# A change to a kernel

A Trainium2 kernel in raw Bass. Each change is traced through the code before it is run; then its result is given, and at the end why.

## The inputs

From the reference program:

~~~python
kernel_name = 'mk_adaln_ffn_d4_seqx_r4_2f38bd'
~~~

The reference program's inputs, by name, type and shape:

~~~text
x: float32 [32, 64, 1024]
cond_128: float32 [32, 128]
fside_S_0: float32 [64]
L0_cond_W0: float32 [128, 128]
L0_cond_b0: float32 [128]
L0_cond_W1: float32 [128, 128]
L0_cond_b1: float32 [128]
L0_cond_W2: float32 [128, 8]
L0_cond_b2: float32 [8]
L0_cond_weight: float32 [8, 64, 64, 1]
L0_cond_bias_k: float32 [8, 64]
L0_ffn_route_w: float32 [8, 1024]
L0_ffn_A: float32 [8, 16, 1024]
L0_ffn_Bw: float32 [8, 1024, 16]
L1_cond_weight: float32 [64, 16, 9]
L1_cond_c_weight: float32 [64, 128]
L1_ffn_weight: float32 [1024, 1024]
L1_ffn_bias: float32 [1024]
L2_cond_weight: float32 [64, 16, 9]
L2_cond_c_weight: float32 [64, 128]
L2_ffn_base_w: float32 [1024, 1024]
L2_ffn_base_b: float32 [1024]
L2_ffn_A: float32 [64, 1024]
L2_ffn_B: float32 [16, 1024, 64]
L2_ffn_router_w: float32 [16, 1024]
L3_cond_W0: float32 [128, 128]
L3_cond_b0: float32 [128]
L3_cond_W1: float32 [128, 128]
L3_cond_b1: float32 [128]
L3_cond_W2: float32 [128, 8]
L3_cond_b2: float32 [8]
L3_cond_weight: float32 [8, 64, 64, 1]
L3_cond_bias_k: float32 [8, 64]
L3_ffn_gate_w: float32 [1024, 8]
L3_ffn_up_w: float32 [1024, 2048]
L3_ffn_down_w: float32 [2048, 1024]
L3_ffn_fc1_w: float32 [1024, 512]
L3_ffn_fc2_w: float32 [512, 1024]
L3_ffn_expert_w: float32 [512, 512]
L3_ffn_ln_gamma: float32 [1024]
L3_ffn_ln_beta: float32 [1024]
~~~

## The kernel

This version passes the check below. Parts that the changes do not touch are left out, as marked.

~~~python
from contextlib import ExitStack
import concourse.bass as bass
from concourse import mybir
F32 = mybir.dt.float32
F32R = mybir.dt.float32r
ALU = mybir.AluOpType
ACT = mybir.ActivationFunctionType
AX = mybir.AxisListType
P = 128
BATCH, CH, D = 32, 64, 1024
NT = BATCH * CH // P
KC = D // P
HALF = D // 2
# ... lines 14 to 17 left out
GI = CH // GROUPS
# ... lines 19 to 38 left out
LAST = 224096
def slot(n):
    return 165824 + 4 * D * n
# ... lines 42 to 45 left out
def place(nc, origin, name, at, shape, dt=F32):
# ... lines 47 to 50 left out
class Scope:
# ... lines 52 to 55 left out
    def split(self, name, shape):
        return self.sb(name + "_hi", shape, F32R), self.sb(name + "_lo", shape, F32R)
# ... lines 58 to 62 left out
    def sems(self, names):
        return [self.semaphore(n) for n in names.split()]
    def slot_sems(self, name, slots=2):
        return [self.semaphore(f"{name}{i}") for i in range(slots)]
# ... lines 67 to 101 left out
    at = split_small(dve, order, at + 3, both, n, high, low)
# ... lines 103 to 131 left out
    def at(name, address, shape, dt=F32):
        return place(nc, UPPER, name, address, shape, dt)
# ... lines 134 to 152 left out
def phase_first(nc, K, A, SC):
    with ExitStack() as ctx:
        s_ = Scope(nc, ctx)
        buf = first_buffers(nc)
        pack, rows, agg, bk, h0, h1, lg, ex, att, m2, z, rz, attT, ctx12, bias3, scb, den, quo, scb127, tmp, xT, hp, h, wh, whT, small = [
# ... lines 158 to 172 left out
        po = s_.banks("po", 2)
# ... lines 174 to 181 left out
        stored_ctx, stored_bias, stored_agg, kept, mats_loaded = K["setup_stored"]
# ... lines 183 to 459 left out
        def _(dve):
# ... lines 461 to 520 left out
            for s in range(NT + LAG0):
# ... lines 522 to 555 left out
                if 0 <= s - 1 < NT:
                    slot = x[:, s - 1, :]
# ... lines 558 to 563 left out
def conv_windows(pe, out, taps, x, xs, b):
    rows = out.rearrange("k (p c) -> k p c", p=KC)
    for g in range(GROUPS):
        cols = rows[:, :, g * GI:(g + 1) * GI]
# ... lines 568 to 570 left out
def load_windows(sp, dram, t, dst, sem, parts=range(KC)):
# ... lines 572 to 574 left out
def shift_windows(act, xs, x, sem):
    act.copy(xs[0:CH, :, 0:P - 1], x[0:CH, :, 1:P]).then_inc(sem, 1)
    act.copy(xs[CH:P, :, 1:P], x[CH:P, :, 0:P - 1]).then_inc(sem, 1)
# ... lines 578 to 611 left out
    names["g_out"] = s_.sb("latent_out", [P, 2, NLAT * P])
# ... lines 613 to 622 left out
    names["cols"] = [s_.sb(n, [P, KC]) for n in ("col_max", "col_keep", "col_shift")]
# ... lines 624 to 629 left out
def phase_l1(nc, K, A, SC, s_, buf, ahead):
# ... lines 631 to 637 left out
    x1_loaded, x2_stored, y2_stored = [s_.slot_sems(n) for n in ("l1_x1_loaded", "x2_stored", "y2_stored")]
    X_loaded = s_.slot_sems("X2_loaded", 3)
    (bias_loaded, base_loaded, kept, mag_made, peaked, turned, quoted, spread, scaled, rounded, z_hi, z_lo, f_mm, xb, x2_part, x2_made,
     Xs_made, conv_done, y2_made, base_rounded, base_rest, g_mm, g_out) = s_.sems(
# ... lines 642 to 679 left out
    def sync(sp):
        sp.dma_start(bias[:], A["L1_ffn_bias"].partition_broadcast(P)).then_inc(bias_loaded, 16)
        sp.wait_ge(g_mm, 4)
# ... lines 683 to 710 left out
    def gpsimd(pool):
# ... lines 712 to 714 left out
        for s in range(NT):
# ... lines 716 to 720 left out
            if 0 <= k < KC:
                pool.wait_ge(base_rounded, k + 1)
                pool.wait_ge(z_lo, KC + k + 1)
                pool.tensor_tensor(base_lo[:, k, :], stage[:], base_hi[:, k, :].bitcast(F32), ALU.subtract).then_inc(base_rest, 1)
    def scalar(act):
        def high(t):
# ... lines 727 to 729 left out
            act.copy(z[t][0][:], y[:, t, :, :]).then_inc(z_hi, 1)
# ... lines 731 to 738 left out
        def latent_out(n):
            act.wait_ge(g_mm, n + 1)
            if n >= 2:
                act.wait_ge(g_stored[n % 2], 16 * (n // 2))
            act.copy(gout[:, n % 2, :], pg[n % 2][:]).then_inc(g_out, 1)
            act.wait_ge(g_out, n + 1)
# ... lines 745 to 757 left out
        for s in range(NT):
# ... lines 759 to 783 left out
            if 0 <= k < KC:
                act.wait_ge(base_loaded, 16 * (k + 1))
                act.wait_ge(z_lo, k + 1)
                act.copy(base_hi[:, k, :], stage[:]).then_inc(base_rounded, 1)
# ... lines 788 to 796 left out
    def vector(dve):
# ... lines 798 to 830 left out
        def round_(t0, n):
            dve.wait_ge(scaled, t0 + n)
            for p in range(KC):
                part = y[:, t0:t0 + n, p, :]
                dve.tensor_scalar(part, part, shift[:, p:p + 1], shift[:, p:p + 1], ALU.add, ALU.subtract).then_inc(rounded, 1)
        def low(t):
# ... lines 837 to 840 left out
            dve.tensor_tensor(z[t][1][:], y[:, t, :, :], z[t][0][:].bitcast(F32), ALU.subtract).then_inc(z_lo, 1)
        def add(t, h):
            half = slice(h * HALF, (h + 1) * HALF)
            if h == 0:
                dve.wait_ge(xb, t + 1)
                if t == 1:
                    dve.wait_ge(g_mm, 6)
# ... lines 848 to 920 left out
    def tensor(pe):
# ... lines 922 to 944 left out
        def latent(a, b):
            for unit in range(a, b):
                n, l = unit // NLAT, unit % NLAT
                k = LATENT[n]
                chunk, at = [(K["fcA"], 0), (K["fcB"], 4), (K["fcC"], 6)][0 if k < 4 else 1 if k < 6 else 2]
                if unit == 0:
                    pe.wait_ge(K["fc_loaded"], 16 * 4)
                if l == 0 and n >= 2:
                    pe.wait_ge(g_out, n - 1)
                last = pe.matmul(pg[n % 2][:], chunk[:, l, (k - at) * P:(k - at + 1) * P], K["exp"][:, l, :],
                                 start=l == 0, stop=l == NLAT - 1)
                if l == NLAT - 1:
                    last.then_inc(g_mm, 1)
# ... lines 958 to 962 left out
        for s in range(NT):
# ... lines 964 to 990 left out
            if s > LAG:
                if s == LAG + 1:
                    pe.wait_ge(g_out, KC)
# ... lines 994 to 1002 left out
def l2_buffers(nc, s_):
    def at(name, address, shape, dt=F32):
        return place(nc, UPPER, name, address, shape, dt)
# ... lines 1006 to 1031 left out
    assert free <= slot(13), free
    names["compare"] = at("route_compare", slot(9) + 8 * NT * RW, [P, 48, E2])
    names["prod"] = at("route_prod", slot(9) + 8 * NT * RW + 4 * NT * E2, [P, 2, NT, E2])
# ... lines 1035 to 1039 left out
    assert free <= LAST, free
    names["expert_of"], names["ids"] = at("expert_of", 223168, [P, 48], I32), at("pair_ids", 223360, [P, 48], I32)
    names["half_tmp"] = at("l2_B_half", slot(13), [P, D], F32R)
    names["rT"] = [both(f"pair_rT{i}", (LAST, TABLES)[i], [P, HALF], 4 * HALF) for i in range(2)]
    names["eo"] = [at(f"expert_out{i}", slot(9 + i), [P, D]) for i in range(4)]
# ... lines 1045 to 1052 stand in the diff
def l3_low_buffers(nc):
    names, free = {}, LOWER
    names["dn"], names["hid"] = [[], []], []
    for v in range(2):
        for i in range(2):
            names["dn"][v].append([place(nc, LOWER, f"down{v}{i}_{part}", free + 4 * D * n, [P, D], F32R)
                                   for n, part in enumerate(("hi", "lo"))])
            free += 8 * D
    for v in range(2):
        names["hid"].append([place(nc, LOWER, f"hid{v}_{part}", free + 8 * D * n, [P, 2, NT // 2 * P], F32R)
                             for n, part in enumerate(("hi", "lo"))])
        free += 16 * D
    return names
def l3_buffers(nc, s_):
    def at(name, address, shape, dt=F32):
        return place(nc, UPPER, name, address, shape, dt)
    names = {}
    names["up"] = [[at(f"up{i}_{part}", address + 4 * D * n, [P, D], F32R) for n, part in enumerate(("hi", "lo"))]
                   for i, address in enumerate((149440, slot(2)))]
    names["raw"] = [at("raw0", 157632, [P, D]), at("raw1", slot(4), [P, D])]
    names["scratch"] = at("scratch", TABLES, [P, D])
    names["x3b"], names["act_f"] = at("l3_x3b", slot(0), [P, 2, D]), at("hidden", slot(5), [P, 2, HALF])
    names["acc"] = at("acc", slot(6), [P, NT // 2, D])
# ... lines 1076 to 1084 left out
    names["pu"] = s_.ctx.enter_context(nc.psum_tensor("pu", [P, 4 * HALF], F32))
    names["pd"] = [s_.banks(f"pd{v}_", 2) for v in range(2)]
    return names
# ... lines 1088 to 1095 stand in the diff
    base = K["l2_base"]
    mats_src = SC["mats"][1].rearrange("(t b) (i o) -> t b i o", b=2, i=CH)
    bias3_rows = SC["bias3"].rearrange("b o -> (b o)")
    ranks = tr[1]
    po = [po[0:2], po[2:4]]
# ... lines 1101 to 1117 stand in the diff
        return min(4, NEXP - 4 * g)
    def load_war(act):
        act.dma_start(war[:], A["l2_war"]).then_inc(war_loaded, 16)
    def load_first_y2(act):
        for c in range(2):
            act.dma_start(y2[:, chunk(c)], tile_of(SC["y2T"], 0)[:, chunk(c)]).then_inc(y_loaded[c], 16)
    def first_y2_high(act):
        for c in range(2):
            act.wait_ge(y_loaded[c], 16)
            act.copy(y2s[0][:, chunk(c)], y2[:, chunk(c)]).then_inc(y2_hi, 1)
    def first_y2_low(pool):
        for c in range(2):
            pool.wait_ge(y2_hi, c + 1)
            pool.tensor_tensor(y2s[1][:, chunk(c)], y2[:, chunk(c)], y2s[0][:, chunk(c)].bitcast(F32), ALU.subtract).then_inc(y2_lo, 1)
# ... lines 1132 to 1150 left out
    def router_out(act, t):
# ... lines 1152 to 1156 left out
        act.copy(lg[:, t, :], ea[t % 2][:, R2:R2 + E2]).then_inc(routed_out, 1)
        act.copy(res[:, t, :], ea[t % 2][:, 0:R2]).then_inc(routed_out, 1)
    def all_expert_rows(eng):
        for b, sem in enumerate(eo_stored):
            eng.wait_ge(sem, 16 * len(range(b, NEXP, 4)))
    def mixed_tiles(s):
        return (2 * s - 2, 2 * s - 1) if s else ()
    def sync(sp):
        def x3_in(t):
            if t >= 4:
                sp.wait_ge(x3_loaded[t % 4], 16 * (t // 4))
            sp.dma_start(x3[t][:], tile_of(SC["x2"], t)).then_inc(x3_loaded[t % 4], 16)
        def x3_again(t):
            old = X3_BEFORE[t]
            sp.wait_ge(x3b_stored[old % 4], 16 * (old // 4 + 1))
            sp.wait_ge(y_mm, 2 * (old + 1))
            x3_in(t)
        def y2_in(t, c):
            sp.wait_ge(prior["y2_stored"][t % 2], 16 * (t // 2 + 1))
            sp.wait_ge(y2_lo, 2 * (t - 1) + c + 1)
            sp.dma_start(y2[:, chunk(c)], tile_of(SC["y2T"], t)[:, chunk(c)]).then_inc(y_loaded[c], 16)
        def B_in(q):
            sp.dma_start(B_raw[:, 2 * q:2 * q + 2, :], A["l2_B"][:, 2 * q:2 * q + 2, :]).then_inc(B_loaded[q // 2], 16)
        def rows_in(g):
            if g >= 3:
                sp.wait_ge(twice, g - 2)
                sp.wait_ge(row_ids, g - 2)
            sp.dma_start(G[:, g % 3, 0:rows_of(g), :], SC["pairs"][4 * g * P:(4 * g + rows_of(g)) * P, :].rearrange(
                "(n p) c -> p n c", p=P)).then_inc(G_loaded[g % 3], 16)
        def deltas_in(t):
            if t >= 2:
                sp.wait_ge(x3_made, t - 1)
            for j in range(2):
                rows = (j * NT + t) * P
                sp.dma_start(d[t % 2][j][:], SC["eo"][rows:rows + P, :]).then_inc(d_loaded[t % 2], 16)
# ... lines 1192 to 1243 left out
        sp.wait_ge(tr_mm, NGRP)
        x3_in(7)
        sp.wait_ge(twice, NGRP)
        sp.wait_ge(row_ids, NGRP)
# ... lines 1248 to 1267 left out
    def gpsimd(pool):
# ... lines 1269 to 1283 left out
        for i in range(NEXP):
            if i % 4 == 0:
                pool.wait_ge(row_ids, i // 4 + 1)
            pool.wait_ge(eo_act, i + 1)
            pool.wait_ge(eo_dve, i + 1)
            pool.indirect_dma_start(SC["eo"], bass.IndirectOffsetOnAxis(ap=ids[:, i:i + 1], axis=0), eo[i % 4][:], None,
                                    bounds_check=PAIRS - 1, oob_is_err=False).then_inc(eo_stored[i % 4], 16)
        for s in range(9):
            for t in mixed_tiles(s):
# ... lines 1293 to 1307 stand in the diff
            act.wait_ge(base_mm, 2 * (t - 1) + c + 1)
            act.copy(y2s[0][:, chunk(c)], y2[:, chunk(c)]).then_inc(y2_hi, 1)
        def B_split(e):
# ... lines 1311 to 1316 left out
            act.copy(half_tmp[R2:P, :], B_raw[R2:P, e, :]).then_inc(B_half, 1)
            act.copy(B[0:R2, e, :], B_raw[0:R2, e, :]).then_inc(B_top, 1)
        def pair_rows_twice(g):
            n = rows_of(g)
            act.wait_ge(G_loaded[g % 3], 16 * (g // 3 + 1))
            if g >= 2:
                act.wait_ge(tr_mm, g - 1)
            act.copy(Gd[:, g % 2, 0:n, :, :], G[:, g % 3, 0:n, 0:R2].unsqueeze(2).to_broadcast([P, n, 2, R2])).then_inc(twice, 1)
        def r_high(g):
            n = rows_of(g) * P
            act.wait_ge(tr_mm, g + 1)
            if g >= 2:
                act.wait_ge(eo_mm, 8 * (g - 1))
            act.copy(rT[g % 2][0][:, 0:n], tr[g % 2][:, 0:n]).then_inc(r_hi, 1)
        def expert_out(i):
            act.wait_ge(eo_mm, 2 * i + 1)
            if i >= 4:
                act.wait_ge(eo_stored[i % 4], 16 * (i // 4))
            act.copy(eo[i % 4][:, 0:HALF], out_banks[i % 2][0][:]).then_inc(eo_act, 1)
        def mats_in(t):
            if t >= 2:
                act.wait_ge(y_mm, 2 * (t - 1))
                act.wait_ge(y3_made, 2 * (t - 1))
            for b in range(2):
                part = slice(b * CH, (b + 1) * CH)
                act.dma_start(mats[part, t % 2, part], mats_src[t, b, :, :]).then_inc(mats_loaded[t % 2], 16)
            act.dma_start(bias3[:, t % 2, :], bias3_rows[t * P:(t + 1) * P].partition_broadcast(P)).then_inc(bias3_loaded[t % 2], 16)
        act.wait_ge(K["l2_loaded"], 16)
        act.copy(K["gate_s"][:, :, 0, :], K["gate"][:]).then_inc(gate_hi, 1)
        act.copy(K["ones_r"][:], K["ones"][:]).then_inc(ones_cut, 1)
# ... lines 1347 to 1350 left out
        act.copy(brow[:], brow_raw[:]).then_inc(bias_hi, 1)
# ... lines 1352 to 1380 left out
        act.wait_ge(eo_mm, 2 * NEXP)
        act.wait_ge(mats_zeroed, 1)
        mats_in(0)
        mats_in(1)
        for s in range(9):
            if 8 + s < NT:
# ... lines 1387 to 1403 stand in the diff
        first["up_hi"](act, 0)
        act.wait_ge(x3b_stored[1], 16 * 3)
        act.wait_ge(x3b_stored[2], 16 * 3)
        act.wait_ge(y_mm, 2 * 11)
        first["up_hi"](act, 1)
    def vector(dve):
        def y2_low(t, c):
            dve.wait_ge(y2_hi, 2 * t + c + 1)
            dve.tensor_tensor(y2s[1][:, chunk(c)], y2[:, chunk(c)], y2s[0][:, chunk(c)].bitcast(F32), ALU.subtract).then_inc(y2_lo, 1)
        def base_out(t):
            dve.wait_ge(x3_loaded[t % 4], 16 * (t // 4 + 1))
            dve.wait_ge(base_mm, 2 * (t + 1))
            if t == NT - 1:
                dve.wait_ge(x3_made, NT)
            for h in range(2):
                dve.tensor_tensor(x3[t][:, chunk(h)], po[t % 2][h][:], x3[t][:, chunk(h)], ALU.add).then_inc(x3p_made, 1)
        def B_low(e):
            dve.wait_ge(B_half, e + 1)
            dve.tensor_tensor(B[R2:P, e, :], B_raw[R2:P, e, :], half_tmp[R2:P, :].bitcast(F32), ALU.subtract).then_inc(B_rest, 1)
# ... lines 1423 to 1426 left out
        def choose():
# ... lines 1428 to 1432 left out
            dve.tensor_tensor(ex[:], lg[:], spread(m[:]), ALU.subtract).then_inc(route, 1)
# ... lines 1434 to 1445 left out
            dve.tensor_tensor(e2[:], m2[:], m[:], ALU.subtract).then_inc(route, 1)
# ... lines 1447 to 1455 left out
        def weigh():
# ... lines 1457 to 1469 left out
            for j in range(2):
                part = slice(j * NT, (j + 1) * NT)
                dve.tensor_tensor(val[:, part, 0:R2], res[:], w[:, part].unsqueeze(2).to_broadcast([P, NT, R2]), ALU.mult).then_inc(route, 1)
            dve.wait_ge(route, R1B)
        def rank():
# ... lines 1475 to 1479 left out
            dve.tensor_scalar(tiles[:, own], tiles[:, own], ROUND, ROUND, ALU.add, ALU.subtract).then_inc(route, 1)
# ... lines 1481 to 1489 left out
            dve.tensor_tensor(tiles[:, pad], scan2[:, own], tiles[:, own], ALU.subtract).then_inc(route, 1)
# ... lines 1491 to 1509 left out
        def row_numbers(g):
            n = rows_of(g)
            dve.wait_ge(G_loaded[g % 3], 16 * (g // 3 + 1))
            dve.tensor_copy(ids[:, 4 * g:4 * g + n], G[:, g % 3, 0:n, R2]).then_inc(row_ids, 1)
        def r_low(g):
            n = rows_of(g) * P
            dve.wait_ge(r_hi, g + 1)
            dve.tensor_tensor(rT[g % 2][1][:, 0:n], tr[g % 2][:, 0:n], rT[g % 2][0][:, 0:n].bitcast(F32), ALU.subtract).then_inc(r_lo, 1)
        def expert_out(i):
            dve.wait_ge(eo_mm, 2 * i + 2)
            if i >= 4:
                dve.wait_ge(eo_stored[i % 4], 16 * (i // 4))
            dve.tensor_copy(eo[i % 4][:, HALF:D], out_banks[i % 2][1][:]).then_inc(eo_dve, 1)
        def add_deltas(t):
            dve.wait_ge(d_loaded[t % 2], 32 * (t // 2 + 1))
# ... lines 1525 to 1528 left out
            dve.tensor_tensor(x3[t][:], x3[t][:], d[t % 2][0][:], ALU.add).then_inc(d_first, 1)
            dve.wait_ge(d_first, t + 1)
# ... lines 1531 to 1554 stand in the diff
        dve.wait_ge(gate_lo, 1)
        dve.tensor_tensor(K["gate"][0:2 * EG, 0, :], K["ident"][0:2 * EG, 0:EG], K["ident"][0:2 * EG, EG:2 * EG], ALU.add).then_inc(gate_lo, 1)
        dve.wait_ge(gate_lo, 2)
        prior["conv_out"](dve, NT - 2)
        dve.wait_ge(bias_hi, 1)
        dve.tensor_tensor(brow[BR - 1:BR, :], bias_tmp[BR - 1:BR, :], brow[BR - 1:BR, :].bitcast(F32), ALU.subtract).then_inc(bias_lo, 1)
# ... lines 1561 to 1580 left out
        dve.memset(mats[:], 0.0).then_inc(mats_zeroed, 1)
# ... lines 1582 to 1597 left out
        for s in range(9):
            for t in mixed_tiles(s):
                add_deltas(t)
            if 8 + s < NT:
                y2_low(8 + s, 0)
                y2_low(8 + s, 1)
            base_out(7 + s)
# ... lines 1605 to 1611 stand in the diff
            return split_product(pe, po[t % 2][h][:], [v[:, k * P:(k + 1) * P] for v in y2s],
                                 [v[:, k, chunk(h)] for v in base], k == 0, False)
        def base_start(t, c):
            if c == 0:
                if t >= 2:
                    pe.wait_ge(x3p_made, 2 * (t - 1))
                elif t == 1:
# ... lines 1619 to 1622 left out
                if t == 7:
                    pe.wait_ge(eo_act, NEXP - 1)
                    pe.wait_ge(eo_dve, NEXP - 1)
# ... lines 1626 to 1650 left out
        def turn_rows(g):
            pe.wait_ge(twice, g + 1)
            if g >= 2:
                pe.wait_ge(r_lo, g - 1)
# ... lines 1655 to 1658 left out
            last.then_inc(tr_mm, 1)
        def expert_tile(i):
            g, n = i // 4, i % 4
            if n == 0:
                pe.wait_ge(r_lo, g + 1)
            if i >= 2:
                pe.wait_ge(eo_act, i - 1)
                pe.wait_ge(eo_dve, i - 1)
            at = pe.value_load(expert_of[0:1, i:i + 1], min_val=0, max_val=(E2 - 1) * D)
            for h in range(2):
# ... lines 1669 to 1671 left out
                last.then_inc(eo_mm, 1)
        def mix(t):
            pe.wait_ge(x3_made, t + 1)
            pe.wait_ge(x3p_made, 2 * (t + 1))
            pe.wait_ge(mats_loaded[t % 2], 32 * (t // 2 + 1))
            if t >= 2:
                pe.wait_ge(y3_made, 2 * (t - 1))
            else:
                pe.wait_ge(eo_act, NEXP)
                pe.wait_ge(eo_dve, NEXP)
            for h in range(2):
# ... lines 1683 to 1685 left out
                last.then_inc(y_mm, 1)
# ... lines 1687 to 1723 left out
    return dict(sync=sync, gpsimd=gpsimd, scalar=scalar, vector=vector, tensor=tensor, y_ready=y_ready, y3_stored=y3_stored,
                x3b_stored=x3b_stored, x3p_made=x3p_made, y3_made=y3_made,
                ahead=dict(war=load_war, y2_load=load_first_y2, y2_high=first_y2_high, y2_low=first_y2_low, tables=make_tables,
                           router=router, router_out=router_out, r_mm=r_mm))
def split_product(pe, out, lhs, rhs, first, last):
    pairs = [(0, 0)] + [(0, 1)] * (len(rhs) > 1) + [(1, 0)] * (len(lhs) > 1)
    for n, (a, b) in enumerate(pairs):
        mm = pe.matmul(out, lhs[a], rhs[b], start=first and n == 0, stop=last and n == len(pairs) - 1)
    return mm
def phase_l3(nc, K, A, SC, out, s_, buf, prior):
    HT = NT // 2
    TOK = HT * P
    NB = TOK // HALF
    dn, hid, scratch, logits, top, gate_sum, sums, up, raw, acc, x3b, act_f, gamma, pu_all, pd = [buf[n] for n in (
        "dn hid scratch logits top gate_sum sums up raw acc x3b act_f gamma pu pd").split()]
    nmean, ssq, root, inv = buf["rows"]
    y, y_raw, gate, eps = K["y"], K["y_raw"], K["gate_s"], buf["eps"]
    y_ready, y3_stored, x3b_stored, x3p_made, y3_made = [prior[n] for n in (
        "y_ready y3_stored x3b_stored x3p_made y3_made").split()]
    gT = scratch[0:2 * EG, :]
    pu = [pu_all[:, q * HALF:(q + 1) * HALF] for q in range(2 * NB)]
    up_loaded, y_loaded, beta_added = s_.slot_sems("up_loaded"), s_.slot_sems("y3_loaded"), s_.slot_sems("beta_added")
    x3b_loaded, out_stored = K["x3b_loaded"], K["out_stored"]
# ... lines 1747 to 1754 stand in the diff
    ORDER = [0, 2, 1, 3]
    def first_raw(sp, i):
        sp.dma_start(raw[i][:], tile_of(A["up"], i)).then_inc(up_loaded[i], 16)
    def mixed_stored(eng):
# ... lines 1759 to 1765 stand in the diff
    def first_up_lo(dve, i):
        dve.wait_ge(up_hi, i + 1)
        dve.tensor_tensor(up[i][1][:], raw[i][:], up[i][0][:].bitcast(F32), ALU.subtract).then_inc(up_lo, 1)
    def prime(pe):
# ... lines 1770 to 1772 left out
        pe.sem_inc(dn_mm, 2 * HT)
        pe.sem_inc(added, 4)
    def steps(body):
        def fori(eng):
            for half in range(2):
# ... lines 1778 to 1780 left out
                with eng.Fori(0, (HPAIR - 2) // 2) as i:
# ... lines 1782 to 1787 left out
    def sync(sp):
# ... lines 1789 to 1796 left out
                sp.wait_ge(up_lo, 2 * g + i + 1)
                sp.dma_start(raw[i][:], tile_of(downs, c + i)).then_inc(dn_loaded[u][i], 16)
        for half in range(2):
# ... lines 1800 to 1806 stand in the diff
                    pair(NPAIR * half + 2 + 2 * n + r, 2 + 2 * n + r, r, False)
            for j in range(HPAIR, NPAIR):
                pair(NPAIR * half + j, j, j % 2, True)
# ... lines 1810 to 1821 stand in the diff
            for T in range(HT * half, HT * (half + 1)):
                pool.dma_start(tile_of(SC["x3b"], T), A["L3_ffn_ln_beta"].partition_broadcast(P), accum_op=ALU.add).then_inc(beta_added[half], 16)
        def body(g, u, use, half, front, back, lat=False, lat_back=False, first=False, end=False):
            if end and front:
                load_y(g)
            if end:
                for t in range(HT):
                    T = HT * (half - 1) + t
                    pool.wait_ge(out_made, T + 1)
                    pool.dma_start(tile_of(out, T), acc[:, t, :]).then_inc(out_stored, 16)
            if front:
                for i in range(2):
                    pool.wait_ge(dn_hi, 2 * g + i + 1)
                    pool.tensor_tensor(dn[u][i][1][:], raw[i][:], dn[u][i][0][:].bitcast(F32), ALU.subtract).then_inc(dn_lo, 1)
# ... lines 1836 to 1839 left out
    def scalar(act):
        def up_part(g, i):
            act.wait_ge(up_loaded[i], 16 * (g + 1))
            act.wait_ge(up_mm, Q * g + (ORDER.index(NB * i + NB - 1 if i else 1) + 1 if isinstance(g, int) and g == 1 else NB * (i + 1)))
            act.copy(up[i][0][:], raw[i][:]).then_inc(up_hi, 1)
        def dn_part(u, use, i):
            act.wait_ge(dn_loaded[u][i], 16 * use)
            act.copy(dn[u][i][0][:], raw[i][:]).then_inc(dn_hi, 1)
        def load(T):
# ... lines 1849 to 1856 stand in the diff
                act.activation(pu_all[:, 0:D], acc[:, T % HT, :], ACT.Square, bias=nmean[:, T:T + 1],
                               accum_out=ssq[:, T:T + 1]).then_inc(ssq_made, 1)
                act.wait_ge(ssq_made, T + 1)
                act.activation(root[:, T:T + 1], ssq[:, T:T + 1], ACT.Sqrt, bias=eps[:, 0:1], scale=1.0 / D).then_inc(rooted, 1)
                if 0 < T % HT < HT - 1:
                    act.wait_ge(out_made, T)
                    load(T + 1)
        def body(g, u, use, half, front, back, lat=False, lat_back=False, first=False, end=False):
            if end:
                if half == 1:
                    mixed_stored(act)
# ... lines 1868 to 1874 stand in the diff
            if opening:
                act.wait_ge(x3b_stored[0], 16 * 4)
                act.wait_ge(y3_made, 2 * NT)
            def turn_gate(n):
                act.wait_ge(g_mm, NB * half + n + 1)
                if end:
                    act.wait_ge(out_made, HT * half)
                act.copy(gT[:, n * HALF:(n + 1) * HALF], pd[n][0][0:2 * EG, :]).then_inc(gT_made, 1)
# ... lines 1883 to 1885 left out
            for k, q in enumerate(ORDER if opening else range(Q)):
                i, cols = q // NB, slice((q % NB) * HALF, (q % NB + 1) * HALF)
# ... lines 1888 to 1890 left out
                if k == 0:
                    act.wait_ge(dn_mm, HT * (g + 2 if end else g + 1))
                if lat:
                    act.copy(hid[u][0][:, i, cols], pu[q]).then_inc(h_hi, 1)
                else:
# ... lines 1896 to 1901 left out
                    act.copy(hid[u][0][:, i, cols], act_f[:, k % 2, :]).then_inc(h_hi, 1)
# ... lines 1903 to 1911 left out
    def vector(dve):
        def up_rest(g, i):
            dve.wait_ge(up_hi, 2 * g + i + 1)
            dve.tensor_tensor(up[i][1][:], raw[i][:], up[i][0][:].bitcast(F32), ALU.subtract).then_inc(up_lo, 1)
        first_up_lo(dve, 1)
        def add(g, t, half, lat_back, first, end):
            dve.wait_ge(dn_mm, HT * g + 2 * (t + 1) if end else HT * (g + 1) + t + 1)
            T = HT * half + t
            for h in range(2):
                part, bank = acc[:, t, h * HALF:(h + 1) * HALF], pd[t % 2][h][:]
# ... lines 1922 to 1927 left out
                else:
                    last = dve.tensor_tensor(part, bank, part, ALU.add)
                last.then_inc(added, 2 if end else 1)
        def centre(T):
# ... lines 1932 to 1936 left out
            dve.scalar_tensor_tensor(out=scratch[:], in0=acc[:, T % HT, :], scalar=nmean[:, T:T + 1], in1=gamma[:],
                                     op0=ALU.add, op1=ALU.mult).then_inc(weighed, 1)
        def finish(T):
# ... lines 1940 to 1943 left out
            dve.wait_ge(x3b_loaded[T % 2], 16 * (T // 2 + 1))
            dve.scalar_tensor_tensor(out=acc[:, T % HT, :], in0=scratch[:], scalar=inv[:, T:T + 1], in1=x3b[:, T % 2, :],
                                     op0=ALU.mult, op1=ALU.add).then_inc(out_made, 1)
# ... lines 1947 to 1953 stand in the diff
                dve.max(out=top[:, t, :], in_=logits[:, t * EG:(t + 1) * EG]).then_inc(topped, 1)
            dve.wait_ge(topped, HT * (half + 1))
# ... lines 1956 to 1963 stand in the diff
                        finish(T - 1)
                    add(g, t, half - 1, lat_back, first, end)
                    dve.wait_ge(added, 2 * HT * (g - 2) + 4 * (t + 2))
                    dve.tensor_scalar(nmean[:, T:T + 1], sums[:, T, 0:1], sums[:, T, 1:2], -1.0 / D,
                                      ALU.add, ALU.mult).then_inc(centred, 1)
# ... lines 1969 to 1974 stand in the diff
            elif first:
                mixed_stored(dve)
            opening = isinstance(g, int) and g == 0
            for k, q in enumerate(ORDER if opening else range(Q)):
                if front:
                    i, cols = q // NB, slice((q % NB) * HALF, (q % NB + 1) * HALF)
                    dve.wait_ge(h_hi, Q * g + k + 1)
                    dve.tensor_tensor(hid[u][1][:, i, cols], pu[q] if lat else act_f[:, k % 2, :],
                                      hid[u][0][:, i, cols].bitcast(F32), ALU.subtract).then_inc(h_lo, 1)
# ... lines 1984 to 1991 left out
                    add(g, 2 * q + 1, half, lat_back, first, end)
        steps(body)(dve)
# ... lines 1994 to 2000 stand in the diff
            i, n = q // NB, q % NB
            pe.wait_ge(up_lo, 2 * g + i + 1)
            y_there(pe, n, half)
            pe.wait_ge(h_lo, Q * g + (ORDER.index(q) if isinstance(g, int) and g == 1 else q) + 1)
            for k in range(KC):
                last = split_product(pe, pu[q], [w[:, k * P:(k + 1) * P] for w in up[i]],
                                     [v[:, k, n * HALF:(n + 1) * HALF] for v in y], k == 0, k == KC - 1)
            last.then_inc(up_mm, 1)
        def downward(g, u, t):
# ... lines 2010 to 2013 left out
            pe.wait_ge(added, 2 * (HT * (g - 1) + t + 1))
# ... lines 2015 to 2019 left out
        def downward_both(g, t):
# ... lines 2021 to 2023 left out
            if t < 2:
                pe.wait_ge(added, 2 * (HT * (g - 2) + t + 1))
            else:
                pe.wait_ge(added, 2 * HT * (g - 2) + 4 * t)
# ... lines 2028 to 2033 left out
        def body(g, u, use, half, front, back, lat=False, lat_back=False, first=False, end=False):
# ... lines 2035 to 2037 left out
            def gate_block(n):
                y_there(pe, n, half)
                for k in range(KC):
                    cols = slice(n * HALF, (n + 1) * HALF)
# ... lines 2042 to 2047 left out
                last.then_inc(g_mm, 1)
            def turn_gate():
                pe.wait_ge(gT_made, NB * (half + 1))
# ... lines 2051 to 2053 left out
                last.then_inc(g_turned, 1)
            if isinstance(g, int) and g == 0:
                pe.wait_ge(x3p_made, 2 * NT)
                gate_block(0)
                pe.wait_ge(y3_made, 2 * NT)
# ... lines 2059 to 2064 left out
                pe.wait_ge(g_out, half + 1)
            elif isinstance(g, int) and g % NPAIR == 0 and front:
                pe.wait_ge(added, 2 * (HT * g + 2))
                for n in range(NB):
                    gate_block(n)
                pe.wait_ge(ssq_made, HT * half)
# ... lines 2071 to 2074 left out
                pe.wait_ge(g_out, half + 1)
            elif not end:
                for q in range(Q):
                    if front:
# ... lines 2079 to 2085 left out
def build(nc, A, out):
    SC = {}
    for name, shape in (("bias3", (BATCH, CH)), ("g", (NLAT, P, KC, P)), ("x1", (NT, P, D)), ("x2", (NT, P, D)),
                        ("y2T", (NT, P, D)), ("x3b", (NT, P, D))):
# ... lines 2090 to 2096 stand in the diff
    with ExitStack() as ctx:
        s = Scope(nc, ctx)
        K = dict(ident=s.sb("ident", [P, P]))
# ... lines 2100 to 2106 left out
        K["l2_base"] = s.split("l2_base", [P, KC, D])
        K["taps_loaded"], K["l0_loaded"], K["l2_loaded"] = s.sems("taps_loaded l0_weights_loaded l2_weights_loaded")
        K["x3b_loaded"] = s.slot_sems("x3b_loaded")
        K["g_stored"] = s.slot_sems("g_stored")
        K["out_stored"], K["fc_loaded"] = s.sems("out_stored fc_loaded")
        K["setup_stored"] = s.sems("ctx_stored bias3_stored agg_stored setup_kept mats0_loaded")
# ... lines 2113 to 2236 left out
~~~

## The check

Each version is built for the chip and then run in the instruction-level simulator with its race detector on. The run must end, and the outputs must be finite and agree with the reference within bounds. A version can fail by a data race, a semaphore race, a deadlock, NaN or inf, wrong values, a read of memory that it has not written, or a refusal by the build. The simulator fills memory that was never written with NaN and refuses most reads of bytes that still belong to an earlier tile.

## Change 1, to the kernel above

~~~diff
--- before.py
+++ after.py
@@ -1045,8 +1045,7 @@
     names["x3"] = [at(f"l2_x3_{t}", slot(n), [P, D]) for t, n in enumerate(X3_AT)]
     names["d"] = [[at(f"delta{u}{j}", slot(9 + 2 * u + j), [P, D]) for j in range(2)] for u in range(2)]
     names["mats"], names["bias3"] = at("mats3", 228288, [P, 2, P]), at("l2_bias3", TABLES, [P, 2, P])
-    names["y3"] = [at("l2_y3_0", slot(7), [P, D]), at("l2_y3_1", LAST, [P, D])]
-    names["y3h"] = [at("l2_y3h_0", slot(1), [P, D], F32R), at("l2_y3h_1", slot(13), [P, D], F32R)]
+    names["y3"] = [at(f"l2_y3_{i}", address, [P, D]) for i, address in enumerate((slot(7), LAST, slot(1), slot(13)))]
     names["y"], names["y_raw"] = both("y3", UPPER, [P, KC, D], 4 * KC * D), at("y3_raw", UPPER + 4 * KC * D, [P, KC, D])
     names["ea"], names["tr"], names["po"] = s_.banks("l2_ea", 2), s_.banks("l2_tr", 2), s_.banks("l2_po", 4)
     return names
@@ -1088,8 +1087,8 @@
 def phase_l2(nc, K, A, SC, s_, buf, first, prior):
     B, B_raw, y2s, y2, war, blank, lg, below, every, pos, expert_of, ids, G, Gd, res, brow, brow_raw, bias_tmp, val, taken, pick = [buf[n] for n in (
         "B B_raw y2s y2 war blank lg below every pos expert_of ids G Gd res brow brow_raw bias_tmp val taken pick").split()]
-    half_tmp, rT, eo, x3, d, mats, bias3, y3, y3h, y, y_raw, ea, tr, po = [buf[n] for n in (
-        "half_tmp rT eo x3 d mats bias3 y3 y3h y y_raw ea tr po").split()]
+    half_tmp, rT, eo, x3, d, mats, bias3, y3, y, y_raw, ea, tr, po = [buf[n] for n in (
+        "half_tmp rT eo x3 d mats bias3 y3 y y_raw ea tr po").split()]
     ge, key, lg2, ex, posf, steps, count, steps_int, pair_int, compare, prod = [buf[n] for n in (
         "ge key lg2 ex posf steps count steps_int pair_int compare prod").split()]
     m, kmax, m2, e2, z, tot, w, tiles, scan1, scan2 = [buf[n] for n in "m kmax m2 e2 z tot w tiles scan1 scan2".split()]
@@ -1101,17 +1100,18 @@
     out_banks = [ea, po[1]]
     py = [ea, tr]
     R1A, R1B, R2A = 15, 23, 36
-    mats_loaded, bias3_loaded, d_loaded, y3_stored, y_ready, y_loaded = [s_.slot_sems(n) for n in (
-        "mats3_loaded bias3_loaded delta_loaded y3_stored y_ready l2_y_loaded").split()]
+    mats_loaded, bias3_loaded, d_loaded, y_ready, y_loaded = [s_.slot_sems(n) for n in (
+        "mats3_loaded bias3_loaded delta_loaded y_ready l2_y_loaded").split()]
+    y3_stored = s_.slot_sems("y3_stored", 4)
     x3_loaded, x3b_stored, eo_stored = s_.slot_sems("l2_x3_loaded", 4), s_.slot_sems("x3b_stored", 4), s_.slot_sems("expert_stored", 4)
     G_loaded, B_loaded = s_.slot_sems("pair_loaded", 3), s_.slot_sems("l2_B_loaded", 4)
     (war_loaded, tables_step, blank_stored, r_mm, routed_out, y2_hi, y2_lo, base_mm, x3p_made, bias_zeroed, bias_loaded, bias_hi, bias_lo,
      ones_cut, gate_hi, gate_lo, ids_made, route, exps, rank_mm, val_stored, B_top, B_half, B_rest) = s_.sems(
         "l2_war_loaded route_tables blank_stored router_mm router_out y2_hi y2_lo base_mm x3_base l2_bias_zeroed l2_bias_loaded l2_bias_hi "
         "l2_bias_lo ones_cut gate_hi gate_lo pair_ids route_step exp_done rank_mm pairs_stored l2_B_top l2_B_half l2_B_rest")
-    (row_ids, twice, tr_mm, r_hi, r_lo, eo_mm, eo_act, eo_dve, mats_zeroed, d_first, x3_made, y_mm, y3_made, y3_hi, y3_lo) = s_.sems(
+    (row_ids, twice, tr_mm, r_hi, r_lo, eo_mm, eo_act, eo_dve, mats_zeroed, d_first, x3_made, y_mm, y3_made, y3_hi) = s_.sems(
         "row_ids pair_twice pair_turned rT_hi rT_lo expert_mm expert_out_act expert_out_dve mats3_zeroed delta_first x3_made y3_mm y3_made "
-        "y3_hi y3_lo")
+        "y3_hi")
     def chunk(c):
         return slice(c * HALF, (c + 1) * HALF)
     def rows_of(g):
@@ -1293,15 +1293,12 @@
                 pool.wait_ge(x3_made, t + 1)
                 pool.wait_ge(x3p_made, 2 * (t + 1))
                 pool.dma_start(tile_of(SC["x3b"], t), x3[t][:]).then_inc(x3b_stored[t % 4], 16)
-            for t in mixed_tiles(s):
+            for t in range(NT - 4, NT) if s == 8 else () if s == 7 else mixed_tiles(s):
                 if t >= NT // 2:
                     n = t - NT // 2
-                    pool.wait_ge(y3_hi, t + 1)
-                    pool.dma_start(SC["y3"][0][:, :, n * P:(n + 1) * P],
-                                   y3h[t % 2][:].bitcast(F32).rearrange("p (k j) -> p k j", k=KC)).then_inc(y3_stored[t % 2], 16)
-                    pool.wait_ge(y3_lo, n + 1)
-                    pool.dma_start(SC["y3"][1][:, :, n * P:(n + 1) * P],
-                                   y3[t % 2][:].rearrange("p (k j) -> p k j", k=KC)).then_inc(y3_stored[t % 2], 16)
+                    pool.wait_ge(y3_made, 2 * (t + 1))
+                    pool.dma_start(SC["y3"][:, :, n * P:(n + 1) * P],
+                                   y3[n % 4][:].rearrange("p (k j) -> p k j", k=KC)).then_inc(y3_stored[n % 4], 16)
     def scalar(act):
         def y2_high(t, c):
             act.wait_ge(y_loaded[c], 16 * (t + 1))
@@ -1387,17 +1384,10 @@
                 y2_high(8 + s, 0)
                 y2_high(8 + s, 1)
             for t in mixed_tiles(s):
-                act.wait_ge(y3_made, 2 * (t + 1))
                 if t < NT // 2:
-                    if t == NT // 2 - 1:
-                        act.wait_ge(x3b_stored[1], 16 * 2)
-                        act.wait_ge(x3b_stored[2], 16 * 2)
+                    act.wait_ge(y3_made, 2 * (t + 1))
                     cols = slice(t * P, (t + 1) * P)
                     act.copy(y[0][:, :, cols], y_raw[:, :, cols]).then_inc(y3_hi, 1)
-                else:
-                    if t >= NT // 2 + 2:
-                        act.wait_ge(y3_stored[t % 2], 32 * ((t - NT // 2) // 2))
-                    act.copy(y3h[t % 2][:], y3[t % 2][:]).then_inc(y3_hi, 1)
                 if t + 2 < NT:
                     mats_in(t + 2)
         act.wait_ge(base_mm, 2 * NT)
@@ -1531,24 +1521,23 @@
             dve.tensor_tensor(x3[t][:], x3[t][:], d[t % 2][1][:], ALU.add).then_inc(x3_made, 1)
         def y3_out(t):
             dve.wait_ge(bias3_loaded[t % 2], 16 * (t // 2 + 1))
-            if t >= NT // 2 + 2:
-                dve.wait_ge(y3_stored[t % 2], 32 * ((t - NT // 2) // 2))
-            elif t == NT // 2:
-                dve.wait_ge(x3b_stored[3], 16 * 2)
+            n = t - NT // 2
+            if n >= 4:
+                dve.wait_ge(y3_stored[n % 4], 16)
+            elif n in (0, 2, 3):
+                old = {0: 7, 2: 5, 3: 6}[n]
+                dve.wait_ge(x3b_stored[old % 4], 16 * (old // 4 + 1))
             for h in range(2):
                 dve.wait_ge(y_mm, 2 * t + h + 1)
                 if t < NT // 2:
                     out = y_raw[:, 4 * h:4 * h + 4, t * P:(t + 1) * P]
                 else:
-                    out = y3[t % 2][:, chunk(h)].rearrange("p (c k) -> p c k", c=4)
+                    out = y3[n % 4][:, chunk(h)].rearrange("p (c k) -> p c k", c=4)
                 dve.tensor_tensor(out, py[t % 2][h][:].rearrange("p (c k) -> p c k", c=4),
                                   bias3[:, t % 2, :].unsqueeze(1).to_broadcast([P, 4, P]), ALU.add).then_inc(y3_made, 1)
         def y3_low(t):
             cols = slice(t * P, (t + 1) * P)
             dve.wait_ge(y3_hi, t + 1)
-            if t >= NT // 2:
-                dve.tensor_tensor(y3[t % 2][:], y3[t % 2][:], y3h[t % 2][:].bitcast(F32), ALU.subtract).then_inc(y3_lo, 1)
-                return
             dve.tensor_tensor(y[1][:, :, cols], y_raw[:, :, cols], y[0][:, :, cols].bitcast(F32), ALU.subtract).then_inc(y_ready[t // 4], 1)
         dve.wait_ge(gate_hi, 1)
         dve.tensor_tensor(K["gate_s"][:, :, 1, :], K["gate"][:], K["gate_s"][:, :, 0, :].bitcast(F32), ALU.subtract).then_inc(gate_lo, 1)
@@ -1605,7 +1594,8 @@
             for t in mixed_tiles(s):
                 y3_out(t)
             for t in mixed_tiles(s):
-                y3_low(t)
+                if t < NT // 2:
+                    y3_low(t)
         first["up_lo"](dve, 0)
     def tensor(pe):
         def base_part(t, k, h):
@@ -1747,8 +1737,12 @@
     dn_loaded = [s_.slot_sems(f"down_loaded{v}") for v in range(2)]
     up_hi, up_lo, dn_hi, dn_lo, up_mm, relu, squared, h_hi, h_lo, dn_mm, added = s_.sems(
         "up_hi up_lo down_hi down_lo up_mm relu squared hid_hi hid_lo down_mm added")
-    g_mm, gT_made, g_turned, g_out, topped, g_summed = s_.sems(
-        "gate_mm gateT_made gate_turned gate_out gate_topped gate_summed")
+    g_mm, gT_made, g_turned, g_out, topped, g_summed, y_hi = s_.sems(
+        "gate_mm gateT_made gate_turned gate_out gate_topped gate_summed y3_again_hi")
+    y_lo = s_.slot_sems("y3_again_lo")
+    YP = KC // 2
+    def y_piece(n, c):
+        return slice(2 * c, 2 * c + 2), slice(n * HALF, (n + 1) * HALF)
     gamma_loaded, eps_set, centred, ssq_made, rooted, inverted, weighed, out_made = s_.sems(
         "gamma_loaded eps_set neg_mean_made sum_sq_made root_made rstd_made weighed out_made")
     Q = 2 * NB
@@ -1759,7 +1753,7 @@
         for sem in x3b_stored:
             eng.wait_ge(sem, 16 * NT // 4)
         for sem in y3_stored:
-            eng.wait_ge(sem, 32 * NT // 4)
+            eng.wait_ge(sem, 32)
     def first_up_hi(act, i):
         act.wait_ge(up_loaded[i], 16)
         act.copy(up[i][0][:], raw[i][:]).then_inc(up_hi, 1)
@@ -1800,7 +1794,7 @@
             for r in range(2):
                 pair(NPAIR * half + r, r, r, False, asked=half == 0 and r == 0)
             if half == 0:
-                sp.wait_ge(y3_stored[1], 32 * NT // 4)
+                sp.wait_ge(y3_stored[1], 32)
                 sp.dma_start(gamma[:], A["L3_ffn_ln_gamma"].partition_broadcast(P)).then_inc(gamma_loaded, 16)
             with sp.Fori(0, HPAIR // 2 - 1) as n:
                 for r in range(2):
@@ -1810,12 +1804,11 @@
     def gpsimd(pool):
         def load_y(g):
             for sem in y3_stored:
-                pool.wait_ge(sem, 32 * NT // 4)
+                pool.wait_ge(sem, 32)
             for n in range(NB):
                 pool.wait_ge(up_mm, Q * (g + 1) - NB + 1 + n)
-                for part in range(2):
-                    cols = slice(n * HALF, (n + 1) * HALF)
-                    pool.dma_start(y[part][:, :, cols], SC["y3"][part][:, :, cols]).then_inc(y_loaded[n], 16)
+                cols = slice(n * HALF, (n + 1) * HALF)
+                pool.dma_start(y_raw[:, :, cols], SC["y3"][:, :, cols]).then_inc(y_loaded[n], 16)
         def add_beta(half):
             for sem in x3b_stored:
                 pool.wait_ge(sem, 16 * NT // 4)
@@ -1849,8 +1842,15 @@
             if T % HT == 0:
                 act.wait_ge(beta_added[T // HT], 16 * HT)
             act.dma_start(x3b[:, T % 2, :], tile_of(SC["x3b"], T)).then_inc(x3b_loaded[T % 2], 16)
-        def norm(half):
+        def y_high(n, c):
+            k, cols = y_piece(n, c)
+            act.wait_ge(y_loaded[n], 16)
+            act.copy(y[0][:, k, cols], y_raw[:, k, cols]).then_inc(y_hi, 1)
+        def norm(half, again):
             for T in range(HT * half, HT * (half + 1)):
+                if again and T % HT in (1, 2):
+                    for c in range(2):
+                        y_high(1, 2 * (T % HT - 1) + c)
                 act.wait_ge(centred, T + 1)
                 if T:
                     act.wait_ge(ssq_made, T)
@@ -1868,7 +1868,10 @@
                 load(HT * (half - 1))
                 load(HT * (half - 1) + 1)
                 act.wait_ge(h_lo, Q * g + 2)
-                norm(half - 1)
+                if front:
+                    for c in range(YP):
+                        y_high(0, c)
+                norm(half - 1, front)
             if not front:
                 return
             opening = isinstance(g, int) and g == 0
@@ -1947,7 +1950,7 @@
         def gate_top(half):
             dve.wait_ge(g_turned, half + 1)
             if half == 0:
-                dve.wait_ge(y3_stored[1], 32 * NT // 4)
+                dve.wait_ge(y3_stored[1], 32)
             dve.tensor_copy(logits[:], pd[0][1][:, 0:HT * EG]).then_inc(g_out, 1)
             dve.wait_ge(g_out, half + 1)
             for t in range(HT):
@@ -1956,8 +1959,15 @@
             dve.tensor_tensor(gate_sum[:, HT * half:HT * (half + 1)].unsqueeze(2), top[:, :, 0:1], top[:, :, 1:2],
                               ALU.add).then_inc(g_summed, 1)
             dve.wait_ge(g_summed, half + 1)
+        def y_low(n, c):
+            k, cols = y_piece(n, c)
+            dve.wait_ge(y_hi, YP * n + c + 1)
+            dve.tensor_tensor(y[1][:, k, cols], y_raw[:, k, cols], y[0][:, k, cols].bitcast(F32), ALU.subtract).then_inc(y_lo[n], 1)
         def body(g, u, use, half, front, back, lat=False, lat_back=False, first=False, end=False):
             if end:
+                if front:
+                    for c in range(YP):
+                        y_low(0, c)
                 for t in range(HT):
                     T = HT * (half - 1) + t
                     if t == HT - 1:
@@ -1969,6 +1979,8 @@
                     if 0 < t < HT - 1:
                         finish(T - 1)
                     centre(T)
+                    if front and 2 <= t < 2 + YP:
+                        y_low(1, t - 2)
                 finish(T)
             if first and half:
                 dve.wait_ge(out_stored, 16 * HT)
@@ -1994,7 +2006,7 @@
     def tensor(pe):
         def y_there(pe, n, half):
             if half:
-                pe.wait_ge(y_loaded[n], 32)
+                pe.wait_ge(y_lo[n], YP)
             else:
                 pe.wait_ge(y_ready[n], 4)
         def upward(g, q, half):
@@ -2090,7 +2102,7 @@
         SC[name] = nc.dram_tensor("scratch_" + name, shape, F32).ap()
     SC["ctx"] = [nc.dram_tensor(f"scratch_ctx{i}", (BATCH, CH), F32).ap() for i in range(2)]
     SC["mats"] = [nc.dram_tensor(f"scratch_mats{i}", (BATCH, CH * CH), F32).ap() for i in range(2)]
-    SC["y3"] = [nc.dram_tensor(f"scratch_y3_{part}", (P, KC, NT // 2 * P), F32).ap() for part in ("hi", "lo")]
+    SC["y3"] = nc.dram_tensor("scratch_y3", (P, KC, NT // 2 * P), F32).ap()
     SC["pairs"] = nc.dram_tensor("scratch_pairs", ((NEXP + 1) * P, RW), F32).ap()
     SC["eo"] = nc.dram_tensor("scratch_expert_out", (PAIRS, D), F32).ap()
     SC["g2"] = SC["g"].rearrange("c p k j -> c p (k j)")
~~~

### Trace

1. The diff in order.
- l2 buffers: `y3` becomes four F32 tiles at slot(7), LAST, slot(1), slot(13); `y3h` goes.
- Semaphores: `y3_stored` grows from 2 to 4; `y3_lo` goes.
- Pool: one store per tile t>=8, with none at s=7 and tiles 12..15 at s=8.
- Scalar: the waits for x3b tiles 5 and 6 at t=7 go, as do the `y3h` copies.
- Vector: `y3_out` waits on `y3_stored` or `x3b_stored`; `y3_low` runs only for t<8.
- L3: new `y_hi`, `y_lo[2]`, `y_piece`, `y_high`, `y_low`; `load_y` fills `y_raw`; counts become 32.
- DRAM `SC["y3"]` becomes one tensor.

2. Numbers: NT=16, HT=8, NB=2, KC=8, YP=4. slot(1)=169920, slot(7)=194496, slot(13)=219072 to 223168, LAST=224096 to 228192. `expert_of` starts at 223168 and mats at 228288. The four ranges are the old ones, so space does not grow and nothing overlaps these neighbours.

3. Store counts. n=t-8 runs 0..7, so each `y3_stored[n%4]` gets two DMAs of 16, total 32. `mixed_stored`, `load_y`, `gate_top` and the sync wait all ask for 32. `y3_stored[1]` covers tiles 9 and 13, both in LAST; the address of gamma is in a left-out line.

4. Slot reuse in `y3_out`. mixed_tiles(s) is (2s-2, 2s-1): tiles 8,9 at s=5; 10,11 at s=6; 12,13 at s=7; 14,15 at s=8. Tile 12 (n=4) waits `y3_stored[0]` >= 16, tile 8's store, issued by Pool at s=5. Tile 15 (n=7) waits `y3_stored[3]` >= 16, tile 11's store at s=6. The second store on each semaphore needs `y3_made` from after that wait, so only the first can meet 16.

5. Can postponing the stores of 12 and 13 deadlock? Pool at s=7 stores x3b 12,13 only. At s=8 it first waits `x3_made` 16, which Vector raises at the head of s=8, then `y3_made` 26..32. Vector's waits for 14 and 15 concern stores issued at s=6. No cycle follows.

6. First use of the slots. n=0 waits x3b_stored[3] >= 32 (tile 7), n=2 waits [1] >= 32 (tile 5), n=3 waits [2] >= 32 (tile 6). The removed ACT lines waited for exactly tiles 5 and 6 before slots 1 and 13 were written. `X3_AT` is left out, so which of the two tiles lies in which slot is not visible. Tensor reads of those tiles are closed by `dve.wait_ge(y_mm, 2 * t + h + 1)`: at t=10 it asks 21, past tile 5's 12. n=1 in LAST had no x3b wait before either, and its old holder `rT[0]` was read by expert matmuls that finish before `mix`.

7. Can tile 9's store help meet [1] >= 32? Pool issues it at s=5 after `x3_made` 10, raised by Vector at the head of s=5; the new wait runs in s=6. Formerly ACT waited for tile 5 before y3_hi 8, which Vector awaited at the end of s=4, so tile 9's issue followed tile 5's completion. That chain is gone. The Trainium skill warns that two DMAs in flight on one semaphore can fill a count early. This is a real weakening.

8. How far this reaches the check. After its loop, ACT waits x3b_stored[1] >= 48 for tile 9 and x3b_stored[2] >= 48 for tile 10. Tile 13's store needs `x3_made` 14 and tile 14's needs 15, and no printed line makes either follow the earlier completion. That tolerated pattern has the same queue and form, though the sync lines that might order it are left out. Tile 5's store is issued at s=3, two steps before tile 9's. The risk remains open but is not proved a failure.

9. Removed ACT waits on `y3_made` for t>=8. `mats_in(t+2)` itself waits `y_mm` and `y3_made` at 2*(t+1), so mats and bias3 reuse stays guarded. After the loop, `up_hi` 1 has `y_mm` 22 and both x3b waits; the opening L3 body waits `y3_made` 32.

10. L3 aliasing. `both("y3", UPPER, ..., 4 * KC * D)` puts the low part at UPPER+32768, which is where `y_raw` also lies. So `load_y` overwrites the low part. Its `up_mm` wait, Q*(g+1)-NB+1+n, is the one that already guarded both parts. `y_high` writes y[0] only after `y_loaded[n]` >= 16, so it follows the same guard. `y_low` subtracts in place, element for element, after `y_hi`.

11. Counts of the pieces. ACT does (0,0..3), then (1,0),(1,1) at T%8=1 and (1,2),(1,3) at T%8=2: y_hi 1..8. Vector waits 4n+c+1, giving 1..4 and then 5..8 at t=2..5. `y_lo[n]` ends at 4, and `pe.wait_ge(y_lo[n], YP)` asks 4. Slices 2c:2c+2 over c=0..3 cover all eight k; n covers both column halves. With `front` false at the last end, no piece repeats.

12. Deadlock at the half boundary. Vector's first `y_low` needs ACT's `y_high(0,0)`, which needs `y_loaded[0]`, hence products already issued for the earlier group (the priming lines are left out). ACT's `h_lo` Q*g+2 wait precedes it, and formerly preceded the norm that Vector's `finish` awaited, so it does not need this body's later `h_lo`. ACT reaches (1,2) after T=1, which needs out_made 1 from `finish(0)` at t=1; Vector asks y_hi 7 only at t=4. No cycle.

13. Operands: ACT copies F32 into F32R, Vector subtracts with bitcast, Pool DMAs with equal F32 dtypes; the operands of the copies and subtracts all lie in SBUF.

14. Weighing: data, counts and waits close. The riskiest new access is the write of y3 tiles 10 and 11 into slots 1 and 13, guarded by the x3b_stored >= 32 waits, with a possible shared-count race as the chief doubt. The forecast is a narrow pass.

Verdict before the run: it passes the check (chance of passing: 57 in 100).

### Result

The version passed the check. It also gave the right result on a Trainium2 chip.

## Why change 1 passed

A near version failed with a semaphore race:

~~~text
SemaphoreRace: DVE (I-6124) waits for semaphore $185 y3_stored0 >= 16, which can be met by Pool (I-3303) (incremented it to 16) and also by Pool (I-3313) (incremented it to 32): on hardware the wait may pass after either.
~~~

From that version to this one:

~~~diff
--- before.py
+++ after.py
@@ -1101,6 +1101,7 @@
     py = [ea, tr]
     R1A, R1B, R2A = 15, 23, 36
-    mats_loaded, bias3_loaded, d_loaded, y3_stored, y_ready, y_loaded = [s_.slot_sems(n) for n in (
-        "mats3_loaded bias3_loaded delta_loaded y3_stored y_ready l2_y_loaded").split()]
+    mats_loaded, bias3_loaded, d_loaded, y_ready, y_loaded = [s_.slot_sems(n) for n in (
+        "mats3_loaded bias3_loaded delta_loaded y_ready l2_y_loaded").split()]
+    y3_stored = s_.slot_sems("y3_stored", 4)
     x3_loaded, x3b_stored, eo_stored = s_.slot_sems("l2_x3_loaded", 4), s_.slot_sems("x3b_stored", 4), s_.slot_sems("expert_stored", 4)
     G_loaded, B_loaded = s_.slot_sems("pair_loaded", 3), s_.slot_sems("l2_B_loaded", 4)
@@ -1298,5 +1299,5 @@
                     pool.wait_ge(y3_made, 2 * (t + 1))
                     pool.dma_start(SC["y3"][:, :, n * P:(n + 1) * P],
-                                   y3[n % 4][:].rearrange("p (k j) -> p k j", k=KC)).then_inc(y3_stored[t % 2], 16)
+                                   y3[n % 4][:].rearrange("p (k j) -> p k j", k=KC)).then_inc(y3_stored[n % 4], 16)
     def scalar(act):
         def y2_high(t, c):
@@ -1523,5 +1524,5 @@
             n = t - NT // 2
             if n >= 4:
-                dve.wait_ge(y3_stored[t % 2], 16 * (n // 2 - 1))
+                dve.wait_ge(y3_stored[n % 4], 16)
             elif n in (0, 2, 3):
                 old = {0: 7, 2: 5, 3: 6}[n]
@@ -1753,5 +1754,5 @@
             eng.wait_ge(sem, 16 * NT // 4)
         for sem in y3_stored:
-            eng.wait_ge(sem, 16 * NT // 4)
+            eng.wait_ge(sem, 32)
     def first_up_hi(act, i):
         act.wait_ge(up_loaded[i], 16)
@@ -1794,5 +1795,5 @@
                 pair(NPAIR * half + r, r, r, False, asked=half == 0 and r == 0)
             if half == 0:
-                sp.wait_ge(y3_stored[1], 16 * NT // 4)
+                sp.wait_ge(y3_stored[1], 32)
                 sp.dma_start(gamma[:], A["L3_ffn_ln_gamma"].partition_broadcast(P)).then_inc(gamma_loaded, 16)
             with sp.Fori(0, HPAIR // 2 - 1) as n:
@@ -1804,5 +1805,5 @@
         def load_y(g):
             for sem in y3_stored:
-                pool.wait_ge(sem, 16 * NT // 4)
+                pool.wait_ge(sem, 32)
             for n in range(NB):
                 pool.wait_ge(up_mm, Q * (g + 1) - NB + 1 + n)
@@ -1950,5 +1951,5 @@
             dve.wait_ge(g_turned, half + 1)
             if half == 0:
-                dve.wait_ge(y3_stored[1], 16 * NT // 4)
+                dve.wait_ge(y3_stored[1], 32)
             dve.tensor_copy(logits[:], pd[0][1][:, 0:HT * EG]).then_inc(g_out, 1)
             dve.wait_ge(g_out, half + 1)
~~~

The fragile place is reuse of the four `y3` slots: tile 12 overwrites what tile 8's store may still be reading. `dve.wait_ge(y3_stored[n % 4], 16)` keeps it right, since each slot has its own semaphore. Only tile 8's store can bring `y3_stored[0]` to 16 before tile 12. The next increment there is tile 12's own store, which Pool issues after `y3_made` 26, raised behind that wait.

The near version counted on `y3_stored[t % 2]`. Tiles 8 and 10 then shared `y3_stored0`, and Pool can issue both stores (s=5, s=6) before Vector asks `16 * (n // 2 - 1)` = 16 for tile 12. Nothing printed orders tile 10's store after that wait or after the completion of tile 8's store, so 16 may be met by either. The message says this: Pool I-3303 raises it to 16, I-3313 to 32, while DVE I-6124 waits for 16. The instruction ids name no tiles, but the counts do: of the printed Vector waits only tile 12's asks 16 of `y3_stored0`, and the first two stores on it are those of tiles 8 and 10.

The deciding rule, which the message applies, is that a wait may not be one that can be met by one increment and also by another; this is ruled out if each increment which the wait does not count is ordered after that wait or after the increments which it counted. The Trainium skill's DMA page agrees: DMAs in flight need a semaphore per slot, as early engine completions fill the count. Final waits follow suit: four semaphores of two stores end at 32, not 64.

The trace in hindsight. The forecast was right. Step 4 decided it: tile 12 waits on tile 8's store alone, and the second store on each semaphore follows that wait. Step 7's open doubt, tile 9's `x3b` store helping meet the 32 meant for tile 5, drew no report from the simulator, and the chip's result was right. Step 8 leaned on a similar pattern elsewhere and stayed open. Steps 3, 6 and 12 touch left-out lines (gamma's address, `X3_AT`, priming), and step 3 says plainly that it cannot see the address.

To carry over. When a change deepens a buffer ring from two slots to four, check that the completion semaphores grow with it, or that each store not counted by a wait is ordered after that wait or after the stores it counted: two stores in flight together on one semaphore can make an intermediate count ambiguous.
